# A change to a kernel

A Trainium2 kernel in raw Bass. Each change is traced through the code before it is run; then its result is given, and at the end why.

## The inputs

The reference program's inputs, by name, type and shape:

~~~text
dense_ctx: float32 [1024, 16]
ids: int32 [1024, 24]
tbl_0: float32 [1000, 16]
tbl_1: float32 [125000, 16]
tbl_2: float32 [125000, 16]
tbl_3: float32 [1250, 16]
tbl_4: float32 [1000, 16]
tbl_5: float32 [12500, 16]
tbl_6: float32 [1250, 16]
tbl_7: float32 [12500, 16]
tbl_8: float32 [1000, 16]
tbl_9: float32 [1250, 16]
tbl_10: float32 [1000, 16]
tbl_11: float32 [1250, 16]
tbl_12: float32 [12500, 16]
tbl_13: float32 [1250, 16]
tbl_14: float32 [1000, 16]
tbl_15: float32 [1250, 16]
tbl_16: float32 [1250, 16]
tbl_17: float32 [12500, 16]
tbl_18: float32 [1000, 16]
tbl_19: float32 [125000, 16]
tbl_20: float32 [125000, 16]
tbl_21: float32 [125000, 16]
tbl_22: float32 [1250, 16]
tbl_23: float32 [125000, 16]
W_top1: float32 [208, 512]
b_top1: float32 [512]
W_top2: float32 [512, 256]
b_top2: float32 [256]
W_top3: float32 [256, 1]
L0_rec_W0: float32 [576, 64]
L0_rec_W1: float32 [1536, 64]
L0_rec_W2: float32 [1536, 64]
~~~

## The kernel

This version passes the check below.

~~~python
from contextlib import ExitStack
import numpy as np
import concourse.bass as bass
from concourse import mybir
F32 = mybir.dt.float32
BF16 = mybir.dt.bfloat16
I32 = mybir.dt.int32
ALU = mybir.AluOpType
ACT = mybir.ActivationFunctionType
AX_X = mybir.AxisListType.X
P = 128
B, F, D = 1024, 24, 16
H = 64
TILES = B // P
COLS = D * P
BLK = 512
HALF = 2 * BLK
PARTS = 3
FP = PARTS * F
N1 = 512
N2 = 256
JS = F // 2 + 1
J_CHUNK = P // F
L1_CHUNKS = -(-JS // J_CHUNK)
L1_ROWS = [F * min(J_CHUNK, JS - J_CHUNK * c) for c in range(L1_CHUNKS)]
COMMON_ROWS = J_CHUNK * F
L2_CHUNKS = F // 2
SEL_L2 = 0
SEL_L1 = SEL_L2 + L2_CHUNKS * P
SEL_COMMON = SEL_L1 + L1_CHUNKS * COMMON_ROWS
SEL_FIELDS = SEL_COMMON + COMMON_ROWS
SEL_COLS = SEL_FIELDS + F
L2_ITEMS = [("L2", c, h) for c in range(L2_CHUNKS) for h in range(2)]
L1_ITEMS = [[("L1", c, h) for c in range(L1_CHUNKS)] for h in range(2)]
L2_BEFORE, L2_BETWEEN = 14, 4
FULL = (L2_ITEMS[:L2_BEFORE] + L1_ITEMS[0] + L2_ITEMS[L2_BEFORE:L2_BEFORE + L2_BETWEEN] + L1_ITEMS[1]
        + L2_ITEMS[L2_BEFORE + L2_BETWEEN:])
PER_STEP = len(FULL)
FIRST_ITEMS = L1_ITEMS[0] + L1_ITEMS[1]
PRO = len(FIRST_ITEMS)
LAG = 3
PAIR_BUFS = 6
COMMON_AT = (11, 12)
DMA_CHUNKS = [1, 3, 5, 7, 9, 11]
DMA_BUFS = 3
def by_dma(what):
    return what[0] == "L2" and what[1] in DMA_CHUNKS
def spread_list(items, commons):
    uses = []
    for n, what in enumerate(items):
        uses += [("common", h) for h in range(2) if commons and n == COMMON_AT[h]]
        if not by_dma(what):
            uses.append(("item", n))
    return uses
SPREADS = spread_list(FULL, True)
SPREADS_LAST = spread_list(L2_ITEMS, False)
SPLIT_AT = 5
SIDE = {5: ("x2t", 0), 6: ("x2t", 1), 7: ("xt", 0), 8: ("xt", 1), 10: ("gram", 0), 12: ("gram", 1),
        13: ("gram", 2), 15: ("gram", 3), 17: ("x0t", 0)}
SIDE_FIRST = {n: s for n, s in SIDE.items() if s[0] in ("xt", "x0t")}
SIDE_LAST = {n: s for n, s in SIDE.items() if s[0] != "xt"}
GK = 4
GROUPS = P // 8
NC = L2_CHUNKS + 1
def build_tower(nc, ids, tables, w0a, w0b, w1, w2, wt1a, wt1b, bt1, wt2, bt2, wt3, dense_t, sel_in,
                mask_in, ident_in, out):
    with ExitStack() as ctx:
        def sb(name, shape, dt=F32):
            return ctx.enter_context(nc.sbuf_tensor(name, shape, dt))
        def sem(name):
            return ctx.enter_context(nc.semaphore(name))
        sel = sb("sel", [FP, SEL_COLS], BF16)
        mask = sb("mask", [P, 8])
        ident = sb("ident", [P, P])
        ident_b = sb("ident_b", [P, P], BF16)
        w0_a = sb("w0_a", [COMMON_ROWS, L1_CHUNKS, H])
        w0_b = sb("w0_b", [COMMON_ROWS, L1_CHUNKS, H])
        w0 = sb("w0", [COMMON_ROWS, L1_CHUNKS, H])
        w1_sb = sb("w1_sb", [P, L2_CHUNKS, H])
        w2_sb = sb("w2_sb", [P, L2_CHUNKS, H])
        wt1a_sb = sb("wt1a_sb", [P, N1])
        wt1b_sb = sb("wt1b_sb", [H + D, N1])
        wt2_sb = sb("wt2_sb", [P, N1 // P, N2])
        wt3_sb = sb("wt3_sb", [P, N2 // P])
        bt1_sb = sb("bt1_sb", [P, N1 // P])
        bt2_sb = sb("bt2_sb", [P, N2 // P])
        ids_sb = sb("ids_sb", [P, TILES, F], I32)
        emb = [sb(f"emb{s}", [P, F * D]) for s in range(2)]
        rest = sb("rest", [P, F * D])
        parts = sb("parts", [P, D, FP], BF16)
        x0parts = [sb(f"x0parts{s}", [FP, COLS], BF16) for s in range(2)]
        common = sb("common", [COMMON_ROWS, COLS])
        x1 = [sb(f"x1_{s}", [P, COLS]) for s in range(2)]
        spread_in = [sb(f"spread_in{s}", [P, COLS]) for s in range(DMA_BUFS)]
        pairs = [sb(f"pairs{s}", [P, HALF]) for s in range(PAIR_BUFS)]
        x2 = sb("x2", [H, COLS])
        x2t = sb("x2t", [P, GROUPS, H])
        x0diag = sb("x0diag", [P, GROUPS, 2, 8, NC])
        gram = sb("gram", [P, NC, B])
        z1 = sb("z1", [P, 2 * TILES, BLK // D])
        zin_b = sb("zin_b", [H + D, B])
        h2 = sb("h2", [P, N2 // P, B])
        y = sb("y", [1, B])
        def h1(m):
            return x1[m // 2][:, (m % 2) * B:(m % 2 + 1) * B]
        x0_dram = [nc.dram_tensor(f"x0_dram{s}", (F, COLS), F32).ap() for s in range(2)]
        spread = [ctx.enter_context(nc.psum_tensor(f"spread{s}", [P, HALF], F32)) for s in range(2)]
        acc2 = ctx.enter_context(nc.psum_tensor("acc2", [P, 2, BLK], F32))
        acc1 = ctx.enter_context(nc.psum_tensor("acc1", [P, BLK], F32))
        misc = ctx.enter_context(nc.psum_tensor("misc", [P, BLK], F32))
        misc_b = misc[0:FP, :].bitcast(BF16)
        const_in = sem("const_in")
        mlp_in = sem("mlp_in")
        ids_in = sem("ids_in")
        const_done = sem("const_done")
        gathered = [sem(f"gathered{s}") for s in range(2)]
        split_step = sem("split_step")
        misc_ready = sem("misc_ready")
        misc_free = sem("misc_free")
        spread_ready = sem("spread_ready")
        common_done = sem("common_done")
        x0_stored = [sem(f"x0_stored{s}") for s in range(2)]
        spread_landed = [sem(f"spread_landed{s}") for s in range(DMA_BUFS)]
        pairs_done = sem("pairs_done")
        main_done = sem("main_done")
        x1_done = sem("x1_done")
        z1_done = sem("z1_done")
        x2_done = sem("x2_done")
        z_ready = sem("z_ready")
        z_fold = sem("z_fold")
        z_copied = sem("z_copied")
        mlp_ready = sem("mlp_ready")
        mlp_done = sem("mlp_done")
        stored = sem("stored")
        def item(i, n):
            return PRO + PER_STEP * i + n
        def uses_of(i):
            return SPREADS if has_next(i) else SPREADS_LAST
        def spread_number(i, use):
            return (2 + PRO) + len(SPREADS) * i + uses_of(i).index(use)
        def spread_slot(i, use):
            return uses_of(i).index(use) % 2
        def rounds(i):
            return 2 if isinstance(i, int) and i == 0 else 2 + len(SIDE_FIRST) + len(SIDE) * (i - 1)
        def side_of(i):
            if isinstance(i, int) and i == 0:
                return SIDE_FIRST
            if isinstance(i, int) and i == TILES - 1:
                return SIDE_LAST
            return SIDE
        def items_of(i):
            return L2_ITEMS if isinstance(i, int) and i == TILES - 1 else FULL
        def has_next(i):
            return not (isinstance(i, int) and i == TILES - 1)
        def has_last(i):
            return not (isinstance(i, int) and i == 0)
        def after(eng, s, value):
            if not (isinstance(value, int) and value <= 0):
                eng.wait_ge(s, value)
        def cols(h, half):
            return slice((2 * h + half) * BLK, (2 * h + half + 1) * BLK)
        def group_cols(t, k):
            return t[:, k * P:(k + 1) * P]
        def steps(eng, body):
            body(0, 0)
            with eng.Fori(0, (TILES - 2) // 2) as turn:
                body(turn * 2 + 1, 1)
                body(turn * 2 + 2, 0)
            body(TILES - 1, 1)
        block = ctx.enter_context(nc.Block())
        @block.sync
        def _(sp):
            sp.dma_start(ids_sb[:, :, :], ids.rearrange("(t p) f -> p t f", p=P)).then_inc(ids_in, 16)
            for dst, src in ((sel, sel_in), (ident, ident_in), (mask, mask_in), (w0_a, w0a), (w0_b, w0b),
                             (w1_sb, w1), (w2_sb, w2)):
                sp.dma_start(dst[:], src).then_inc(const_in, 16)
            for dst, src in ((wt1a_sb[:, :], wt1a), (wt1b_sb[:, :], wt1b), (wt2_sb[:, :, :], wt2), (wt3_sb[:, :], wt3),
                             (bt1_sb[:, :], bt1), (bt2_sb[:, :], bt2), (zin_b[H:H + D, :], dense_t)):
                sp.dma_start(dst, src).then_inc(mlp_in, 16)
            def load_spread(j, i, slot):
                c, buf = DMA_CHUNKS[j], j % DMA_BUFS
                items = items_of(i)
                if j >= DMA_BUFS:
                    sp.wait_ge(pairs_done, item(i, items.index(("L2", DMA_CHUNKS[j - DMA_BUFS], 1))) + 1)
                elif has_last(i):
                    sp.wait_ge(pairs_done, item(i, FULL.index(("L2", DMA_CHUNKS[j - DMA_BUFS], 1)) - PER_STEP) + 1)
                if j == 0:
                    sp.wait_ge(x0_stored[slot], (i - slot) * 8 + 16)
                for e in range(2):
                    sp.dma_start(spread_in[buf][e * H:(e + 1) * H, :],
                                 x0_dram[slot][2 * c + e:2 * c + e + 1, :].to_broadcast([H, COLS]))\
                        .then_inc(spread_landed[buf], 16)
            def body(i, slot):
                for j in range(len(DMA_CHUNKS)):
                    load_spread(j, i, slot)
            steps(sp, body)
            sp.wait_ge(mlp_done, 8 + 4 + 2)
            sp.dma_start(out.rearrange("b o -> o b"), y[:, :]).then_inc(stored, 16)
            sp.wait_ge(stored, 16)
        @block.gpsimd
        def _(pool):
            pool.wait_ge(ids_in, 16)
            for t in range(TILES):
                if t >= 2:
                    pool.wait_ge(split_step, 4 * (t - 1))
                e3 = emb[t % 2][:, :].rearrange("p (f d) -> p f d", f=F)
                for f in range(F):
                    pool.indirect_dma_start(
                        out=e3[:, f, :], out_offset=None, in_=tables[f],
                        in_offset=bass.IndirectOffsetOnAxis(ap=ids_sb[:, t, f:f + 1], axis=0),
                    ).then_inc(gathered[t % 2], 16)
        @block.vector
        def _(dve):
            dve.wait_ge(const_in, 16 * 7)
            dve.tensor_copy(ident_b[:, :], ident[:, :]).then_inc(const_done, 1)
            dve.tensor_tensor(w0[:, :, :], w0_a[:, :, :], w0_b[:, :, :], ALU.add).then_inc(const_done, 1)
            for k in range(GROUPS):
                last = dve.tensor_copy(x0diag[:, k, :, :, L2_CHUNKS],
                                       mask[:, :].rearrange("p (a b) -> p a b", a=1).to_broadcast([P, 2, 8]))
            last.then_inc(const_done, 1)
            def split(t, slot, before):
                src = emb[slot][:, :].rearrange("p (f d) -> p d f", f=F)
                r = rest[:, :].rearrange("p (d f) -> p d f", f=F)
                dve.wait_ge(gathered[slot], (t - slot) * (8 * F) + 16 * F)
                after(dve, misc_ready, before)
                dve.tensor_copy(parts[:, :, 0:F], src).then_inc(split_step, 1)
                dve.wait_ge(split_step, 4 * t + 1)
                dve.tensor_tensor(r, src, parts[:, :, 0:F], ALU.subtract).then_inc(split_step, 1)
                dve.wait_ge(split_step, 4 * t + 2)
                dve.tensor_copy(parts[:, :, F:2 * F], r).then_inc(split_step, 1)
                dve.wait_ge(split_step, 4 * t + 3)
                dve.tensor_tensor(parts[:, :, 2 * F:3 * F], r, parts[:, :, F:2 * F], ALU.subtract)\
                    .then_inc(split_step, 1)
            def product(number, what, source, slot, buf):
                layer, c, h = what
                rows = P if layer == "L2" else L1_ROWS[c]
                other = x1[slot] if layer == "L2" else common
                after(dve, main_done, number - PAIR_BUFS + 1)
                dve.tensor_tensor(pairs[buf][0:rows, :], source[0:rows, :],
                                  other[0:rows, h * HALF:(h + 1) * HALF], ALU.mult).then_inc(pairs_done, 1)
            def sum_x1(tile, h):
                dve.tensor_reduce(z1[:, bass.ds(tile * 2 + h, 1), :].rearrange("p a (k r) -> p (a k) r", r=8),
                                  acc1[:, :].rearrange("p (k d r) -> p k r d", d=D, r=8),
                                  AX_X, ALU.add).then_inc(z1_done, 1)
            split(0, 0, 0)
            for n, what in enumerate(FIRST_ITEMS):
                dve.wait_ge(common_done, what[2] + 1)
                if n == 5:
                    dve.wait_ge(x1_done, 1)
                dve.wait_ge(spread_ready, 2 + n + 1)
                product(n, what, spread[n % 2], 0, n % PAIR_BUFS)
                if n == 5:
                    sum_x1(0, 0)
            z_at0 = [n for n, w in enumerate(FULL) if w[0] == "L1" and w[2] == 0][-1] + LAG + 3
            def body(i, slot):
                for n, what in enumerate(items_of(i)):
                    layer, c, h = what
                    if n == SPLIT_AT and has_next(i):
                        split(i + 1, 1 - slot, last_transposes(i))
                    if c == 0 and layer == "L2":
                        dve.wait_ge(x1_done, 2 * i + h + 1)
                    if c == 0 and layer == "L1":
                        dve.wait_ge(common_done, 2 * (i + 1) + h + 1)
                    if n == z_at0 and has_next(i):
                        dve.wait_ge(x1_done, 2 * (i + 1) + 1)
                    if by_dma(what):
                        j = DMA_CHUNKS.index(c)
                        source = spread_in[j % DMA_BUFS][:, h * HALF:(h + 1) * HALF]
                        landed = len(DMA_CHUNKS) // DMA_BUFS * i + j // DMA_BUFS + 1
                        dve.wait_ge(spread_landed[j % DMA_BUFS], 32 * landed)
                    else:
                        source = spread[spread_slot(i, ("item", n))]
                        dve.wait_ge(spread_ready, spread_number(i, ("item", n)) + 1)
                    product(item(i, n), what, source, slot, n % PAIR_BUFS)
                    if n == 1:
                        sum_x1(i, 1)
                    if n == z_at0 and has_next(i):
                        sum_x1(i + 1, 0)
            def last_transposes(i):
                if isinstance(i, int) and i == 0:
                    return 2
                order = [s for _, s in sorted(SIDE.items())]
                done = order.index(("xt", 1)) + 1
                if isinstance(i, int) and i == 1:
                    return 2 + 2
                return rounds(i) - len(SIDE) + done
            steps(dve, body)
        @block.scalar
        def _(act):
            def copy(dst, src):
                return act.activation(dst, src, ACT.Copy)
            def take(number, what, slot, i):
                kind, r = what
                act.wait_ge(misc_ready, number + 1)
                if kind == "xt":
                    copy(x0parts[1 - slot][:, :].rearrange("p (k d r) -> p d k r", d=D, r=8)[:, r * 8:(r + 1) * 8],
                         misc_b.rearrange("p (d k r) -> p d k r", d=8, r=8)).then_inc(misc_free, 1)
                elif kind == "x0t":
                    x0 = misc[:, 0:GROUPS * F].rearrange("p (k e c) -> p k e c", k=GROUPS, e=2)
                    for b in range(8):
                        last = act.activation(x0diag[:, :, :, b, 0:L2_CHUNKS], x0, ACT.Copy, scale=mask[:, b:b + 1])
                    last.then_inc(misc_free, 1)
                elif kind == "x2t":
                    copy(x2t[:, r * 8:(r + 1) * 8, :], misc[:, :].rearrange("p (k h) -> p k h", k=8))\
                        .then_inc(misc_free, 1)
                else:
                    at = (i - 1) * P + r * GK * 8
                    copy(gram[:, :, bass.ds(at, GK * 8)],
                         misc[:, 0:GK * 8 * NC].rearrange("p (b c) -> p c b", c=NC)).then_inc(misc_free, 1)
            def take_common(number, buf, h, tile, slot):
                if h == 0:
                    after(act, x0_stored[1 - slot], (tile - 1 + slot) * 8)
                act.wait_ge(spread_ready, number + 1)
                copy(common[:, h * HALF:(h + 1) * HALF], spread[buf][0:COMMON_ROWS, :]).then_inc(common_done, 1)
                if h == 1:
                    act.wait_ge(common_done, 2 * tile + 2)
                    act.dma_start(x0_dram[slot], common[0:F, :]).then_inc(x0_stored[slot], 16)
            def take_x1(last_item, h, slot):
                act.wait_ge(main_done, last_item + 1)
                for half in range(2):
                    for dup in range(2):
                        last = copy(x1[slot][dup * H:(dup + 1) * H, cols(h, half)], acc1[half * H:(half + 1) * H, :])
                last.then_inc(x1_done, 1)
            def take_x2(last_item, h):
                act.wait_ge(main_done, last_item + 1)
                for half in range(2):
                    last = copy(x2[:, cols(h, half)], acc2[half * H:(half + 1) * H, h, :])
                last.then_inc(x2_done, 1)
            act.wait_ge(const_in, 16 * 7)
            take(0, ("xt", 0), 1, 0)
            take(1, ("xt", 1), 1, 0)
            for h in range(2):
                take_common(h, h, h, 0, 0)
            for h in range(2):
                take_x1(3 * h + 2, h, 0)
            def last_l1(h):
                return [n for n, w in enumerate(FULL) if w[0] == "L1" and w[2] == h][-1]
            def body(i, slot):
                side = side_of(i)
                if has_last(i):
                    take_x2(item(i, -2), 0)
                    take_x2(item(i, -1), 1)
                at = {}
                rnd = 0
                for n in range(len(items_of(i)) + LAG):
                    if n in side:
                        take(rounds(i) + rnd, side[n], slot, i)
                        rnd += 1
                    if has_next(i):
                        for h in range(2):
                            if n == COMMON_AT[h]:
                                use = ("common", h)
                                take_common(spread_number(i, use), spread_slot(i, use), h, i + 1, 1 - slot)
                        for h in range(2):
                            if n == last_l1(h) + LAG:
                                take_x1(item(i, last_l1(h)), h, 1 - slot)
            steps(act, body)
            act.wait_ge(main_done, item(TILES - 1, len(L2_ITEMS)))
            for h in range(2):
                for half in range(2):
                    last = copy(x2[:, cols(h, half)], acc2[half * H:(half + 1) * H, h, :])
                last.then_inc(x2_done, 1)
            base = rounds(TILES - 1) + len(SIDE_LAST)
            for r, what in enumerate([("x2t", 0), ("x2t", 1)] + [("gram", r) for r in range(4)]):
                take(base + r, what, 0, TILES)
            act.wait_ge(z1_done, 2 * TILES)
            for half in range(2):
                copy(zin_b[0:H, :].rearrange("p (t e b) -> p e t b", e=2, b=BLK // D)[:, half],
                     z1[half * H:(half + 1) * H, :, :]).then_inc(z_copied, 1)
            act.wait_ge(z_fold, 1)
            for b in range(2):
                copy(gram[H:P, L2_CHUNKS, b * BLK:(b + 1) * BLK], acc1[b * H:(b + 1) * H, :]).then_inc(z_copied, 1)
            for n in range(8):
                m, b = n // 2, n % 2
                act.wait_ge(mlp_ready, n + 1)
                if n == 0:
                    act.wait_ge(mlp_in, 16 * 7)
                act.activation(h1(m)[:, b * BLK:(b + 1) * BLK], spread[n % 2][:, 0:BLK], ACT.Relu,
                               bias=bt1_sb[:, m:m + 1]).then_inc(mlp_done, 1)
            for n in range(4):
                m, b = n // 2, n % 2
                act.wait_ge(mlp_ready, 8 + n + 1)
                act.activation(h2[:, m, b * BLK:(b + 1) * BLK], spread[n % 2][:, 0:BLK], ACT.Relu,
                               bias=bt2_sb[:, m:m + 1]).then_inc(mlp_done, 1)
            for b in range(2):
                act.wait_ge(mlp_ready, 12 + b + 1)
                copy(y[:, b * BLK:(b + 1) * BLK], spread[b][0:1, 0:BLK]).then_inc(mlp_done, 1)
        @block.tensor
        def _(pe):
            def spread_x0(first, rows, src, h, ring):
                for half in range(2):
                    last = pe.matmul(spread[ring][0:rows, half * BLK:(half + 1) * BLK], sel[:, first:first + rows],
                                     src[:, cols(h, half)], start=True, stop=True)
                last.then_inc(spread_ready, 1)
            def spread_item(what, x0, x0_next, ring):
                layer, c, h = what
                if layer == "L2":
                    spread_x0(SEL_L2 + c * P, P, x0, h, ring)
                else:
                    spread_x0(SEL_L1 + c * COMMON_ROWS, L1_ROWS[c], x0_next, h, ring)
            def contract(number, what, tile, buf):
                layer, c, h = what
                if c == 0 and layer == "L2":
                    after(pe, x2_done, 2 * (tile - 1) + h + 1)
                if c == 0 and layer == "L1":
                    after(pe, z1_done, 2 * tile + h)
                pe.wait_ge(pairs_done, number + 1)
                chunks = L2_CHUNKS if layer == "L2" else L1_CHUNKS
                for half in range(2):
                    rows = P if layer == "L2" else L1_ROWS[c]
                    w = w1_sb[:, c, :] if layer == "L2" else w0[0:rows, c, :]
                    acc = acc2[half * H:(half + 1) * H, h, :] if layer == "L2" else acc1[half * H:(half + 1) * H, :]
                    last = pe.matmul(acc, w, pairs[buf][0:rows, half * BLK:(half + 1) * BLK],
                                     start=(c == 0), stop=(c == chunks - 1))
                last.then_inc(main_done, 1)
            def side_waits(number, what, i):
                after(pe, misc_free, number)
                if what[0] == "x2t":
                    pe.wait_ge(x2_done, 2 * i)
            def side_round(number, what, slot, i):
                kind, r = what
                if kind == "xt":
                    pe.wait_ge(split_step, 4 * (i + 1) + 4)
                    for d in range(8):
                        last = pe.transpose(misc_b[:, d * P:(d + 1) * P], parts[:, r * 8 + d, :], ident_b[:, :])
                elif kind == "x0t":
                    for k in range(GROUPS):
                        last = pe.matmul(misc[:, k * F:(k + 1) * F], group_cols(x0parts[slot][:, :], k),
                                         sel[:, SEL_FIELDS:SEL_FIELDS + F], start=True, stop=True)
                elif kind == "x2t":
                    for k in range(8):
                        last = pe.transpose(misc[:, k * H:(k + 1) * H], group_cols(x2[:, :], r * 8 + k),
                                            ident[0:H, 0:H])
                else:
                    for k in range(GK):
                        for e in range(2):
                            last = pe.matmul(misc[e * H:(e + 1) * H, k * 8 * NC:(k + 1) * 8 * NC],
                                             x2t[:, r * GK + k, :], x0diag[:, r * GK + k, e, :, :],
                                             start=True, stop=True)
                last.then_inc(misc_ready, 1)
            pe.wait_ge(const_done, 3)
            side_round(0, ("xt", 0), 1, -1)
            side_waits(1, ("xt", 1), -1)
            side_round(1, ("xt", 1), 1, -1)
            pe.wait_ge(misc_free, 2)
            for h in range(2):
                spread_x0(SEL_COMMON, COMMON_ROWS, x0parts[0], h, h)
            for n, what in enumerate(FIRST_ITEMS):
                if n < 2:
                    pe.wait_ge(common_done, n + 1)
                else:
                    pe.wait_ge(pairs_done, n - 1)
                spread_item(what, None, x0parts[0], n % 2)
                if n >= 2:
                    contract(n - 2, FIRST_ITEMS[n - 2], 0, (n - 2) % PAIR_BUFS)
            for n in range(PRO - 2, PRO):
                contract(n, FIRST_ITEMS[n], 0, n % PAIR_BUFS)
            def body(i, slot):
                side = side_of(i)
                items = items_of(i)
                rnd = 0
                uses = uses_of(i)
                for n, what in enumerate(items):
                    late = n in side and side[n][0] == "x2t"
                    if n in side:
                        side_waits(rounds(i) + rnd, side[n], i)
                        if not late:
                            side_round(rounds(i) + rnd, side[n], slot, i)
                    todo = [("common", h) for h in range(2) if has_next(i) and n == COMMON_AT[h]]
                    todo += [] if by_dma(what) else [("item", n)]
                    for use in todo:
                        q = uses.index(use)
                        if q < 2 and not has_last(i):
                            pe.wait_ge(pairs_done, item(i, q - 2) + 1)
                        elif q < 2:
                            pe.wait_ge(pairs_done, item(i, SPREADS[q - 2][1] - PER_STEP) + 1)
                        elif uses[q - 2][0] == "item":
                            pe.wait_ge(pairs_done, item(i, uses[q - 2][1]) + 1)
                        else:
                            pe.wait_ge(common_done, 2 + 2 * i + uses[q - 2][1] + 1)
                        buf = spread_slot(i, use)
                        if use[0] == "common":
                            if use[1] == 0:
                                order = [s for _, s in sorted(side.items())]
                                pe.wait_ge(misc_free, rounds(i) + order.index(("xt", 1)) + 1)
                            spread_x0(SEL_COMMON, COMMON_ROWS, x0parts[1 - slot], use[1], buf)
                        else:
                            spread_item(what, x0parts[slot], x0parts[1 - slot], buf)
                    if n >= LAG:
                        old = items[n - LAG]
                        contract(item(i, n - LAG), old, i if old[0] == "L2" else i + 1, (n - LAG) % PAIR_BUFS)
                    elif has_last(i):
                        contract(item(i, n - LAG), FULL[n - LAG], i - 1, (n - LAG) % PAIR_BUFS)
                    if late:
                        side_round(rounds(i) + rnd, side[n], slot, i)
                    rnd += n in side
            steps(pe, body)
            count = len(L2_ITEMS)
            for n in range(count - LAG, count):
                contract(item(TILES - 1, n), L2_ITEMS[n], TILES - 1, n % PAIR_BUFS)
            pe.wait_ge(x2_done, 2 * TILES)
            base = rounds(TILES - 1) + len(SIDE_LAST)
            side_waits(base, ("x2t", 0), TILES)
            side_round(base, ("x2t", 0), 0, TILES)
            side_waits(base + 1, ("x2t", 1), TILES)
            side_round(base + 1, ("x2t", 1), 0, TILES)
            pe.wait_ge(misc_free, base + 2)
            for r in range(4):
                side_waits(base + 2 + r, ("gram", r), TILES)
                side_round(base + 2 + r, ("gram", r), 0, TILES)
            pe.wait_ge(misc_free, base + 6)
            for c in range(L2_CHUNKS):
                for b in range(2):
                    last = pe.matmul(acc1[b * H:(b + 1) * H, :], w2_sb[:, c, :], gram[:, c, b * BLK:(b + 1) * BLK],
                                     start=(c == 0), stop=(c == L2_CHUNKS - 1))
            last.then_inc(z_fold, 1)
            pe.wait_ge(mlp_in, 16 * 7)
            pe.wait_ge(z_copied, 4)
            for n in range(8):
                m, b = n // 2, n % 2
                if n >= 2:
                    pe.wait_ge(mlp_done, n - 1)
                bank = spread[n % 2][:, 0:BLK]
                pe.matmul(bank, wt1b_sb[:, m * P:(m + 1) * P], zin_b[:, b * BLK:(b + 1) * BLK], start=True, stop=False)
                pe.matmul(bank, wt1a_sb[:, m * P:(m + 1) * P], gram[:, L2_CHUNKS, b * BLK:(b + 1) * BLK],
                          start=False, stop=True).then_inc(mlp_ready, 1)
            pe.wait_ge(mlp_done, 8)
            for n in range(4):
                m, b = n // 2, n % 2
                if n >= 2:
                    pe.wait_ge(mlp_done, 8 + n - 1)
                for k in range(N1 // P):
                    last = pe.matmul(spread[n % 2][:, 0:BLK], wt2_sb[:, k, m * P:(m + 1) * P],
                                     h1(k)[:, b * BLK:(b + 1) * BLK], start=(k == 0), stop=(k == N1 // P - 1))
                last.then_inc(mlp_ready, 1)
            pe.wait_ge(mlp_done, 12)
            for b in range(2):
                for k in range(N2 // P):
                    last = pe.matmul(spread[b][0:1, 0:BLK], wt3_sb[:, k:k + 1], h2[:, k, b * BLK:(b + 1) * BLK],
                                     start=(k == 0), stop=(k == N2 // P - 1))
                last.then_inc(mlp_ready, 1)
def selectors():
    sel = np.zeros((PARTS, F, SEL_COLS), mybir.dt.np(BF16))
    for c in range(L2_CHUNKS):
        for m in range(P):
            sel[:, 2 * c + m // H, SEL_L2 + c * P + m] = 1
    for c in range(L1_CHUNKS):
        for m in range(L1_ROWS[c]):
            sel[:, (m % F + J_CHUNK * c + m // F) % F, SEL_L1 + c * COMMON_ROWS + m] = 1
    for m in range(COMMON_ROWS):
        sel[:, m % F, SEL_COMMON + m] = 1
    for m in range(F):
        sel[:, 2 * (m % L2_CHUNKS) + m // L2_CHUNKS, SEL_FIELDS + m] = 1
    return sel.reshape(FP, SEL_COLS)
def layer1_rows(w):
    w = w.reshape(F, F, H)
    a = np.zeros((L1_CHUNKS, J_CHUNK, F, H), w.dtype)
    b = np.zeros((L1_CHUNKS, J_CHUNK, F, H), w.dtype)
    for j in range(JS):
        for f in range(F):
            g = (f + j) % F
            a[j // J_CHUNK, j % J_CHUNK, f] = w[f, g]
            if 0 < j < F // 2:
                b[j // J_CHUNK, j % J_CHUNK, f] = w[g, f]
    return [np.ascontiguousarray(x.reshape(L1_CHUNKS, COMMON_ROWS, H).transpose(1, 0, 2)) for x in (a, b)]
def kernel(**inputs):
    import concourse.bacc as bacc
    from concourse.bass_utils import run_bass_kernel_spmd
    x = {k: np.asarray(v) for k, v in inputs.items()}
    w0a, w0b = layer1_rows(x["L0_rec_W0"])
    wt1 = x["W_top1"]
    group = np.arange(P)[:, None] % 8 == np.arange(8)[None, :]
    arrays = {
        "ids": x["ids"],
        "w0a": w0a,
        "w0b": w0b,
        "w1": x["L0_rec_W1"].reshape(L2_CHUNKS, P, H).transpose(1, 0, 2),
        "w2": x["L0_rec_W2"].reshape(L2_CHUNKS, P, H).transpose(1, 0, 2),
        "wt1a": wt1[H:3 * H],
        "wt1b": np.concatenate([wt1[0:H], wt1[3 * H:]]),
        "bt1": x["b_top1"].reshape(N1 // P, P).T,
        "wt2": x["W_top2"].reshape(N1 // P, P, N2).transpose(1, 0, 2),
        "bt2": x["b_top2"].reshape(N2 // P, P).T,
        "wt3": x["W_top3"].reshape(N2 // P, P).T,
        "dense_t": x["dense_ctx"].T,
        "sel": selectors(),
        "mask": group.astype(np.float32),
        "ident": np.eye(P, dtype=np.float32),
    }
    for f in range(F):
        arrays[f"tbl_{f}"] = x[f"tbl_{f}"]
    arrays = {k: np.ascontiguousarray(v) for k, v in arrays.items()}
    nc = bacc.Bacc("TRN2", target_bir_lowering=False, num_devices=1)
    ap = {k: nc.dram_tensor(f"in_{k}", v.shape, mybir.dt.from_np(v.dtype), kind="ExternalInput").ap()
          for k, v in arrays.items()}
    out = nc.dram_tensor("out_y", (B, 1), F32, kind="ExternalOutput").ap()
    build_tower(nc, ap["ids"], [ap[f"tbl_{f}"] for f in range(F)], ap["w0a"], ap["w0b"], ap["w1"],
                ap["w2"], ap["wt1a"], ap["wt1b"], ap["bt1"], ap["wt2"], ap["bt2"], ap["wt3"], ap["dense_t"],
                ap["sel"], ap["mask"], ap["ident"], out)
    got = run_bass_kernel_spmd(nc, [{f"in_{k}": v for k, v in arrays.items()}], core_ids=[0])
    return got.results[0]["out_y"]
~~~

## The check

Each version is built for the chip and then run in the instruction-level simulator with its race detector on. The run must end, and the outputs must be finite and agree with the reference within bounds. A version can fail by a data race, a semaphore race, a deadlock, NaN or inf, wrong values, a read of memory that it has not written, or a refusal by the build. The simulator fills memory that was never written with NaN and refuses most reads of bytes that still belong to an earlier tile.

## Change 1, to the kernel above

~~~diff
--- before.py
+++ after.py
@@ -41,7 +41,7 @@
 LAG = 3
 PAIR_BUFS = 6
 COMMON_AT = (11, 12)
-DMA_CHUNKS = [1, 3, 5, 7, 9, 11]
+DMA_CHUNKS = [c for c in range(L2_CHUNKS) if c % 4]
 DMA_BUFS = 3
 def by_dma(what):
     return what[0] == "L2" and what[1] in DMA_CHUNKS
@@ -55,8 +55,8 @@
 SPREADS = spread_list(FULL, True)
 SPREADS_LAST = spread_list(L2_ITEMS, False)
 SPLIT_AT = 5
-SIDE = {5: ("x2t", 0), 6: ("x2t", 1), 7: ("xt", 0), 8: ("xt", 1), 10: ("gram", 0), 12: ("gram", 1),
-        13: ("gram", 2), 15: ("gram", 3), 17: ("x0t", 0)}
+SIDE = {4: ("x2t", 0), 5: ("x2t", 1), 7: ("xt", 0), 9: ("xt", 1), 10: ("gram", 0), 13: ("gram", 1),
+        15: ("gram", 2), 16: ("gram", 3), 18: ("x0t", 0)}
 SIDE_FIRST = {n: s for n, s in SIDE.items() if s[0] in ("xt", "x0t")}
 SIDE_LAST = {n: s for n, s in SIDE.items() if s[0] != "xt"}
 GK = 4
@@ -93,7 +93,7 @@
         x1 = [sb(f"x1_{s}", [P, COLS]) for s in range(2)]
         spread_in = [sb(f"spread_in{s}", [P, COLS]) for s in range(DMA_BUFS)]
         pairs = [sb(f"pairs{s}", [P, HALF]) for s in range(PAIR_BUFS)]
-        x2 = sb("x2", [H, COLS])
+        x2 = sb("x2", [P, 2, BLK])
         x2t = sb("x2t", [P, GROUPS, H])
         x0diag = sb("x0diag", [P, GROUPS, 2, 8, NC])
         gram = sb("gram", [P, NC, B])
@@ -323,9 +323,7 @@
                 last.then_inc(x1_done, 1)
             def take_x2(last_item, h):
                 act.wait_ge(main_done, last_item + 1)
-                for half in range(2):
-                    last = copy(x2[:, cols(h, half)], acc2[half * H:(half + 1) * H, h, :])
-                last.then_inc(x2_done, 1)
+                copy(x2[:, h, :], acc2[:, h, :]).then_inc(x2_done, 1)
             act.wait_ge(const_in, 16 * 7)
             take(0, ("xt", 0), 1, 0)
             take(1, ("xt", 1), 1, 0)
@@ -357,9 +355,7 @@
             steps(act, body)
             act.wait_ge(main_done, item(TILES - 1, len(L2_ITEMS)))
             for h in range(2):
-                for half in range(2):
-                    last = copy(x2[:, cols(h, half)], acc2[half * H:(half + 1) * H, h, :])
-                last.then_inc(x2_done, 1)
+                copy(x2[:, h, :], acc2[:, h, :]).then_inc(x2_done, 1)
             base = rounds(TILES - 1) + len(SIDE_LAST)
             for r, what in enumerate([("x2t", 0), ("x2t", 1)] + [("gram", r) for r in range(4)]):
                 take(base + r, what, 0, TILES)
@@ -429,8 +425,9 @@
                                          sel[:, SEL_FIELDS:SEL_FIELDS + F], start=True, stop=True)
                 elif kind == "x2t":
                     for k in range(8):
-                        last = pe.transpose(misc[:, k * H:(k + 1) * H], group_cols(x2[:, :], r * 8 + k),
-                                            ident[0:H, 0:H])
+                        rows = slice(k // 4 * H, (k // 4 + 1) * H)
+                        last = pe.transpose(misc[:, k * H:(k + 1) * H], group_cols(x2[rows, r, :], k % 4),
+                                            ident[rows, rows])
                 else:
                     for k in range(GK):
                         for e in range(2):
~~~

### Trace

1. Hunks in order.
   - `DMA_CHUNKS` becomes 1,2,3,5,6,7,9,10,11. It touches `SPREADS`, `spread_in`, `spread_landed`, `x0_dram` and the `spread` ring.
   - `SIDE` moves to n = 4,5,7,9,10,13,15,16,18. It touches `misc`, `misc_ready` and `misc_free`.
   - `x2` becomes `[P, 2, BLK]`.
   - `take_x2` and the tail copy move all 128 partitions of one `acc2` bank at once.
   - The x2t transposes read `x2[rows, r, :]` with `ident[rows, rows]`, into `misc`.

2. Ring counts. L2_CHUNKS = 12, JS = 13 and J_CHUNK = 5, so L1 has 3 chunks and FULL has 30 items. L1 h0 sits at 14-16, c7 and c8 at 17-20, L1 h1 at 21-23, c9-c11 at 24-29. The PE-fed L2 chunks are 0, 4 and 8. `SPREADS` is items 0,1,8,9, common 0, common 1, then 14,15,16,19,20,21,22,23: 14 uses. Is the parity kept across steps? The prologue has 2 + 6 = 8 uses and 14 is even, so index modulo 2 stays the slot. `SPREADS_LAST` is 0,1,8,9,16,17. For q < 2 the wait names `SPREADS[-2]` and `SPREADS[-1]`, items 22 and 23, the last users of slots 0 and 1. It closes.

3. Does a PE spread wait cycle with DVE? Common 0 at n = 11 waits `pairs_done` for item 8. DVE's product k needs contractions only through k-6, and PE before n has contracted through n-4. Item 14 waits common 0, item 15 waits common 1, and item 16 waits product 14, which needs contraction 8 while PE has reached 12. Item 22 waits 20 and item 23 waits 21. Every predecessor has k < n, so this shows no cycle.

4. DMA ring. Nine chunks over three buffers give three loads per buffer per tile. `landed` is `3*i + j//3 + 1`: tile 0 buffer 0 waits 32, 64, 96, and tile 7 ends at 32*24 = 768. Load j = 3 (chunk 5) waits for item ("L2", 1, 1), the last reader of buffer 0. In a later tile j = 0,1,2 name chunks 9,10,11 through negative indices, which used buffers 0,1,2. Could a later load fill an earlier count? No: a reload waits for the product whose DVE instruction followed the full `32*landed` wait. Both DMAs of a pair must reach the total.

5. DRAM reuse. In step i, ACT stores common of tile i+1 to `x0_dram[1-slot]`, last read by loads of step i-1. PE issues common 0 only after product item(i,8), so DVE has passed every step i-1 landing wait. ACT then waits `spread_ready`. In the other direction, SP at j = 0 waits `x0_stored[slot]` for 16 on the first even tile, and so on. Both directions close.

6. Side schedule. The sorted order is still x2t0, x2t1, xt0, xt1, gram0-3, x0t, so `rounds` and `last_transposes` keep their values: 2 for i = 0, then the index of xt 1. Is x2 ready at n = 4? PE contracts item(i,-2) at n = 1 and item(i,-1) at n = 2. ACT copies after each, and `side_waits` needs `x2_done` 2*i. Contracting item 1 at n = 4 needs the same value. It is reachable.

7. xt at 7 waits `split_step`, which DVE produces at its n = 5 after product 4; that product needs no contraction PE has yet to issue. xt 1 at 9 precedes common 0 at 11, as its `misc_free` wait requires. ACT's order at each n matches PE's. Grams at 10,13,15,16 read `x0diag` before x0t at 18 overwrites it. The last step has 24 items, so 18 is still inside it.

8. x2 values. Old column (2h+half)*512+q is now partition half*64 plus hidden unit, plane h, column q. In round r, transpose k used column r*1024+k*128. It now takes plane r, half `k // 4`, group `k % 4`. k = 0 gives partitions 0-63 group 0, k = 4 gives partitions 64-127 group 0, k = 7 gives group 3. `ident[64:128, 64:128]` is an identity on the same partitions as the data. Values agree. The ACT copy reads one `acc2` bank, PSUM to SBUF, fp32. `x2` drops from 8 KiB to 4 KiB per partition. Its WAR with the old transposes closes through ACT's earlier `misc_ready` waits.

9. Neighbours on PE. Formerly all eight transposes read partitions 0-63, one row tile. Now k = 0..3 stand on rows 0-63 and k = 4..7 on rows 64-127. All write `misc[:, k*H:(k+1)*H]`: k = 3 fills columns 192-255 and k = 4 columns 256-319, on all 128 partitions of the single 2 KiB `misc` bank. What stands between k = 3 and k = 4? The loop issues them back to back; only the last has `.then_inc(misc_ready, 1)`, and no wait lies inside.

10. Does queue order suffice? The Trainium skill's PSUM page says different row tiles cannot access one PSUM bank at the same time, that software must synchronise them, and that such writes into one bank × quadrant raise PSUM_COLLISION at four or more fp32 columns. Each transpose here writes 64 columns. The TensorE page says tiles on different row groups run concurrently, starting about 4 ns apart, while completing in program order. Disjoint columns do not help, since the conflict is by bank and quadrant. The suspicion stands. It first arises at step 1, n = 4, round 0, then in every x2t round including the two in the tail.

11. Are there other mixed row tiles? `contract` and `spread_x0` operands start at partition 0, and gram uses K = 128 with column halves 0 and 64, which are column tiles. Only the x2t rounds mix row tiles.

12. Weighing. Counts, slots, landing waits and x2 indexing close. The one open place is the k = 3 to k = 4 pair: two row tiles write one `misc` bank with nothing ordering them, a PSUM bank conflict. The remaining doubt is whether the detector treats row tiles separately rather than trusting PE queue order. The forecast is a race report at the first x2t round.

Verdict before the run: it fails with a data race (chance of passing: 42 in 100).

### Result

The version failed with a data race.

~~~text
PsumBankConflict: PSUM bank conflict (core 0): PE WRITE(misc) and the earlier PE WRITE(misc) both use PSUM bank 7, partitions 0-31, and nothing orders them: the earlier instruction is PE instruction #176 and engine PE is only synchronized with PE instructions through #168. PSUM collision: two Tensor Engine matmuls from different row tiles (stationary operands at SBUF partitions 0 and 64, tiling mode 64x128) write the same PSUM bank quadrant (partitions 0-127 and 0-127) without ordering. The PE array runs different row tiles of one tiling mode concurrently; on trn2 this is NRT error 1004 (PSUM_COLLISION) at 4 or more fp32 columns per matmul and silently wrong sums at 1-2 columns.
Prior Instruction I-2209 :  PE Matmult out=[dt.float32@misc_set+192:[[512, 128], [1, 64]]] in=[dt.float32@ident_set:[[128, 64], [1, 64]], dt.float32@x2_set+384:[[1024, 64], [1, 128]]] start_tensor_calc=True stop_tensor_calc=True is_transpose=True tile_size=(64, 128) tile_position=(0, 0) 
Current Instruction I-2210 :  PE Matmult out=[dt.float32@misc_set+256:[[512, 128], [1, 64]]] in=[dt.float32@ident_set+8256:[[128, 64], [1, 64]], dt.float32@x2_set+65536:[[1024, 64], [1, 128]]] start_tensor_calc=True stop_tensor_calc=True is_transpose=True tile_size=(64, 128) tile_position=(64, 0) 
~~~

## Trying a fix

Steps 9 and 10 found it. Prior I-2209 is k = 3 (stationary rows 0, `misc_set+192`), current I-2210 is k = 4 (rows 64, `misc_set+256`), both in bank 7. `x2[rows, r, :]` with the new `rows` set it off. The repair needs a completion wait between the halves in every x2t round.

~~~diff
--- before.py
+++ after.py
@@ -127,4 +127,5 @@
         z1_done = sem("z1_done")
         x2_done = sem("x2_done")
+        x2t_half = sem("x2t_half")
         z_ready = sem("z_ready")
         z_fold = sem("z_fold")
@@ -426,4 +427,7 @@
                 elif kind == "x2t":
                     for k in range(8):
+                        if k == 4:
+                            last.then_inc(x2t_half, 1)
+                            pe.wait_ge(x2t_half, 2 * (i - 1) + r + 1)
                         rows = slice(k // 4 * H, (k // 4 + 1) * H)
                         last = pe.transpose(misc[:, k * H:(k + 1) * H], group_cols(x2[rows, r, :], k % 4),
~~~

The k = 3 transpose now increments `x2t_half` on completion, and PE waits for it before k = 4. Rounds for i = 1 to 8 with r = 0, 1 count 1 to 16, one increment each, so `2 * (i - 1) + r + 1` matches, the tail included. Neighbouring rounds are already parted by `misc_free`. The wait follows its own increment, so it adds no cycle. A second fault hidden in the new DMA or side schedule is the main remaining risk; the recount found none. Chance of passing: 90 in 100.

The patched version passed the check.

The run confirms that the `x2t_half` wait orders the two halves in all sixteen x2t rounds and that the counts close; no second fault showed. The patched version was not run on a chip. The patch cures the fault and keeps each hunk of the change. It gives up the overlap of the two row tiles inside a round. The forecast's numbers hold. No hunk was tested alone.

## Why change 1 failed

The deciding rule is in the Trainium skill's PSUM page and the message: different row tiles must not write one bank × quadrant at once. TensorE queue order and disjoint columns do not help. Before the change, `x2` on partitions 0-63 kept all eight transposes in one row tile. A chip would be harmed: the page measures error 1004 for such matmul writes at four or more fp32 columns, and each write here has 64.

The trace in hindsight. The forecast was right, by the real cause, and steps 9 and 10 are the deciding steps that hold. The result settles step 12's doubt: the detector does treat row tiles separately. That the same pair recurs in each later x2t round, as step 10 says, follows from the loop, but the failing run stopped at the first. The patched version orders the pair in all of them and passes, which agrees with the trace's finding that the counts and waits close.

To carry over. When a change moves part of a matmul or transpose operand to another start partition, list each instruction's row tile and output bank. Two row tiles of one tiling mode writing one bank × quadrant need a wait on completion or an explicit drain between them, even back to back on TensorE with disjoint columns.
